# A change to a kernel

A Trainium2 kernel in raw Bass. Each change is traced through the code before it is run; then its result is given, and at the end why.

## The inputs

The reference program's inputs, by name, type and shape:

~~~text
L0_attn_x: float32 [4, 2048, 256]
L0_attn_W_qkv: float32 [256, 768]
L0_attn_b_qkv: float32 [768]
L0_attn_A_qkv: float32 [256, 8]
L0_attn_B_qkv: float32 [8, 768]
L0_attn_W_proj: float32 [256, 256]
L0_attn_b_proj: float32 [256]
L0_attn_A_proj: float32 [256, 8]
L0_attn_B_proj: float32 [8, 256]
L0_ffn_attn_mask: bool [1024, 1024]
L0_ffn_Wg: float32 [256, 16]
L0_ffn_Wq: float32 [16, 256, 64]
L0_ffn_bq: float32 [16, 64]
L0_ffn_Wkv: float32 [16, 256, 128]
L0_ffn_bkv: float32 [16, 128]
L0_ffn_Wo: float32 [16, 64, 256]
L0_ffn_bo: float32 [256]
L0_ffn_ln_g: float32 [256]
L0_ffn_ln_b: float32 [256]
L1_attn_Wqkv: float32 [768, 256]
L1_attn_bqkv: float32 [768]
L1_attn_Wout: float32 [256, 256]
L1_attn_bout: float32 [256]
L1_attn_proj: float32 [16, 16, 64]
L1_ffn_Wg: float32 [256, 16]
L1_ffn_bg: float32 [16]
L1_ffn_W1: float32 [16, 256, 1024]
L1_ffn_b1: float32 [16, 1024]
L1_ffn_W2: float32 [16, 1024, 256]
L1_ffn_b2: float32 [16, 256]
~~~

## The kernel

This version passes the check below. Parts that the changes do not touch are left out, as marked.

~~~python
from contextlib import ExitStack
import concourse.bass as bass
from concourse import mybir
F32 = mybir.dt.float32
BF16 = mybir.dt.bfloat16
I32 = mybir.dt.int32
ALU = mybir.AluOpType
ACT = mybir.ActivationFunctionType
AX = mybir.AxisListType.X
P = 128
B, N, C = 4, 2048, 256
TOK = B * N
H, D = 16, 16
CH = C // P
SUP = 512
TS = SUP // P
NS = TOK // SUP
HG = 4
NG = H // HG
HW = 32
KB = N // P
PARTS = 3
QROWS = (0, 0, 0, 1, 1, 2)
KROWS = (0, 1, 2, 0, 1, 0)
SR = 16 * len(QROWS)
SRM = SR + PARTS
# ... lines 27 to 32 stand in the diff
        self.sems = []
    def __enter__(self):
        return self
    def __exit__(self, *error):
# ... lines 37 to 40 left out
    def sb(self, name, shape, dt=F32):
        return self.ctx.enter_context(self.nc.sbuf_tensor(f"{self.tag}_{name}", list(shape), dt))
    def ps(self, name, shape, dt=F32):
        return self.ctx.enter_context(self.nc.psum_tensor(f"{self.tag}_{name}", list(shape), dt))
    def sem(self, name):
        self.sems.append(self.nc.alloc_semaphore(f"{self.tag}_{name}"))
        return self.sems[-1]
    def pool_dma_sem(self, name):
        return self.nc.alloc_semaphore(f"{self.tag}_{name}")
    def block(self):
        return self.ctx.enter_context(self.nc.Block())
def wait_alone(eng, semaphore, value):
    eng.wait_ge(semaphore, value)
    eng.nop(nofuse=True)
def identity(nc, pool, tile, ready):
    pool.memset(tile[:, :], 0.0).then_inc(ready, 1)
    pool.wait_ge(ready, 1)
    pool.affine_select(out=tile[:, :], in_=tile[:, :], compare_op=ALU.not_equal, fill=1.0, base=0,
                       pattern=[[-1, P]], channel_multiplier=1).then_inc(ready, 1)
def stage_qkv(nc, x, w, w_bias, a_t, b_up, q_parts, k_parts, v_rows):
    with Core(nc, "qkv") as m:
# ... lines 62 to 70 left out
        full = m.sb("full", [P, 2, SUP])
        rest = m.sb("rest", [P, 2, SUP])
        part = m.sb("part", [P, 4, PARTS, SUP], BF16)
# ... lines 74 to 78 left out
        const_in = m.sem("const_in")
        x_in = [m.pool_dma_sem(f"x_in{par}") for par in range(2)]
# ... lines 81 to 95 left out
        block = m.block()
        @block.sync
        def _(sp):
# ... lines 99 to 104 left out
            with sp.Fori(0, NS // 2) as i:
                for par in range(2):
                    t = 2 * i + par
                    for r in range(4):
                        dst = (q_parts if r < 2 else k_parts)[:, (r % 2) * P:(r % 2 + 1) * P, bass.ds(t * SUP, SUP)]
# ... lines 110 to 112 left out
                    dst = v_rows[bass.ds(t * SUP, SUP), :].rearrange("(j p) n -> p j n", p=P)
# ... lines 114 to 118 left out
        def _(pool):
            identity(nc, pool, ident, ident_ready)
            pool.memset(vout[:, :, :, :, D:HW], 0.0).then_inc(ones_set, 1)
            pool.wait_ge(ones_set, 1)
            pool.memset(vout[:, :, :, :, D:D + 1], 1.0).then_inc(ones_set, 1)
            for par in range(2):
                pool.dma_start(xin[:, par], x[par * SUP:(par + 1) * SUP, :].rearrange("(j p) c -> p j c", p=P)).then_inc(x_in[par], 16)
            with pool.Fori(1, NS // 2) as i:
                for par in range(2):
                    pool.wait_ge(xt_made, CH * (2 * i + par - 1))
                    rows = bass.ds((2 * i + par) * SUP, SUP)
                    pool.dma_start(xin[:, par], x[rows, :].rearrange("(j p) c -> p j c", p=P)).then_inc(x_in[par], 16)
        @block.tensor
        def _(pe):
# ... lines 133 to 174 left out
        def _(act):
            with act.Fori(0, NS // 2) as i:
                for par in range(2):
                    t = 2 * i + par
                    act.wait_ge(xt_made, CH * t + 1)
                    act.activation(xt[:, par, 0], pt[:, 0], ACT.Copy).then_inc(xt_read_a, 1)
                    for r in range(4):
                        act.wait_ge(qk_made, 4 * t + r + 1)
                        act.wait_ge(low_made, (4 * t + r - 1) if r >= 2 else 4 * t)
                        act.wait_ge(qk_out[r], 16 * t)
                        act.activation(full[:, r % 2], pq[:, r % 2], ACT.Identity, bias=bias_col[:, r:r + 1])
                        act.activation(part[:, r, 0], pq[:, r % 2], ACT.Identity,
                                       bias=bias_col[:, r:r + 1]).then_inc(qk_read, 1)
# ... lines 188 to 224 left out
def stage_attention(nc, q_parts, k_parts, v_rows, m_rows, ctx_out):
    with Core(nc, "att") as m:
# ... lines 227 to 267 left out
        PN, PK = N // NP, KB // NP
# ... lines 269 to 273 left out
        block = m.block()
# ... lines 275 to 453 left out
        def _(act):
# ... lines 455 to 474 left out
        def _(dve):
# ... lines 476 to 491 left out
            def step(n, k, one=True, two=True):
                if k < LAST_PIECES:
                    if one:
                        reduce(n + 1, k + AHEAD)
                        if k == LAST_PIECES - 1:
                            split(n + 1)
                elif two:
                    reduce(n + 2, k - LAST_PIECES)
                if k == LAST_PIECES + 1 and one:
                    dve.wait_ge(turned, n + 2)
                    if not (isinstance(n, int) and n == -1):
                        dve.wait_ge(m_stored, 16 * (n + 1))
                    dve.tensor_copy(mt[:, :], sm[0:PARTS * 16, 0, 0, 0:P // 2].bitcast(BF16)).then_inc(turn_read, 1)
# ... lines 505 to 516 left out
def stage_close(nc, tag, ctx_in, x, w, bias, x_out, xt_out, lora=None, gain=None, router=None, delta=0.0):
    with Core(nc, tag) as m:
        LNS = 3 if gain else 1
        RING = 4
        LAG = min(LNS + 2, RING)
# ... lines 522 to 538 left out
        xo_t = m.sb("xo_t", [P, 2, CH, SUP])
        tp = m.ps("tp", [P, 2, SUP])
        ta = m.ps("ta", [P, CH, SUP])
        OUT = 1 if router else 2
        to = m.ps("to", [P, OUT, SUP])
        py = m.ps("py", [P, 2, 2, C])
        if lora:
# ... lines 546 to 550 left out
        if gain:
            x1 = m.sb("x1", [P, RING, TS, C])
            s1 = m.sb("s1", [P, RING, TS, C])
# ... lines 554 to 563 stand in the diff
        lora_made = m.sem("lora_made")
        w_merged = m.sem("w_merged")
        c_in = [m.sem(f"c_in{par}") for par in range(2)]
        x_in = [m.sem(f"x_in{r}") for r in range(RING)]
# ... lines 568 to 583 left out
        gained = m.sem("gained")
        summed = m.sem("summed")
        xo_turned = m.sem("xo_turned")
# ... lines 587 to 596 stand in the diff
            with eng.Fori(1, NS // RING) as i:
                for r in range(RING):
                    step(RING * i + r, r)
            for t in range(NS, NS + LAG + (1 if router else 0)):
                step(t, t % RING)
        def live(u):
            return not isinstance(u, int) or 0 <= u < NS
        def wait(eng, semaphore, value):
            if not isinstance(value, int) or value > 0:
                eng.wait_ge(semaphore, value)
        @block.sync
        def _(sp):
            loads = [(w_in[:, :, :], w.rearrange("(c p) n -> p c n", p=P)), (bias_all[:, :], bias.partition_broadcast(P))]
            if lora:
                loads += [(at[:, :], lora[0]), (bu[:, :], lora[1])]
# ... lines 612 to 618 stand in the diff
                if live(t):
                    b, c = t // CPG, t % CPG
                    src = ctx_in[bass.ds(b * NG * P, NG * P), bass.ds(c * SUP, SUP)].rearrange("(g p) n -> p g n", p=P)
                    if not isinstance(t, int) or t > 1:
                        wait_alone(sp, turned, TS * (t - 1))
                    sp.dma_start(cin[:, r % 2], src).then_inc(c_in[r % 2], 16)
                    if not isinstance(t, int):
                        wait_alone(sp, z_made, 2 * (t - 3))
                    src = x[bass.ds(t * SUP, SUP), :]
                    sp.dma_start(xin[:, r], src.rearrange("(j p) c -> p j c", p=P)).then_inc(x_in[r], 16)
                u, ru = t - LAG, (r - LAG) % RING
                if live(u):
# ... lines 631 to 636 stand in the diff
        @block.gpsimd
        def _(pool):
            identity(nc, pool, ident, ident_ready)
            pool.wait_ge(ident_ready, 2)
# ... lines 641 to 646 stand in the diff
                    pool.tensor_tensor(xin[:, r], xin[:, r], bias_all[:, :].unsqueeze(1).to_broadcast([P, TS, C]),
                                       ALU.add).then_inc(x_biased, 1)
                u, ru = t - 3, (r - 3) % RING
                if gain and live(u):
                    pool.wait_ge(normed[1], TS * (u + 1))
                    pool.tensor_tensor(s1[:, ru], s1[:, ru], ln_g[:, :].unsqueeze(1).to_broadcast([P, TS, C]),
                                       ALU.mult).then_inc(scaled, 1)
# ... lines 654 to 660 stand in the diff
            pe.wait_ge(ident_ready, 2)
            if lora:
                for c in range(CH):
# ... lines 664 to 666 left out
            def turn_ctx(t, r, j):
                wait(pe, turn_read, TS * t + max(j - 1, 0))
# ... lines 669 to 671 left out
            def project(u, ru):
                pe.wait_ge(att_copied, CH * (u + 1))
                wait(pe, z_made, 2 * u)
                for j in range(TS):
                    for c in range(CH):
                        mm = pe.matmul(py[:, j // 2, j % 2], att_t[:, ru % 2, c, j * P:(j + 1) * P], wm[:, c],
# ... lines 678 to 680 left out
            def turn_att(t):
                pe.wait_ge(turn_read, TS * (t + 1))
                wait(pe, att_copied, CH * t)
# ... lines 684 to 687 left out
            def turn_out(u, ru):
                pe.wait_ge(normed[-1], TS * (u + 1))
                for c in range(CH):
                    wait(pe, xo_copied, CH * u + c + 1 - OUT if c or OUT == 1 else CH * u)
                    for j in range(TS):
                        mm = pe.transpose(to[:, c % OUT, j * P:(j + 1) * P], xo[:, ru, j, c * P:(c + 1) * P], ident[:, :])
# ... lines 694 to 704 stand in the diff
                    pe.wait_ge(c_in[r % 2], 16 * (t // 2 + 1))
                    turn_ctx(t, r, 0)
# ... lines 707 to 720 stand in the diff
            act.wait_ge(eps_set, 1)
            def deviation(q, u):
                act.wait_ge(mv_made[q], u + 1)
                act.activation(std[:, q], mv[:, q, :, 1], ACT.Sqrt, bias=eps[:, :]).then_inc(std_made[q], 1)
            def normalise(q, u, ru):
                src = (z, x1, s1)[q] if gain else z
                dst = (x1, s1, xo)[q] if gain else xo
                if q < LNS - 1:
                    wait(act, normed[-1], TS * (u + q - 2))
                else:
                    if not isinstance(u, int) or u >= RING:
                        act.wait_ge(xo_stored[ru], 16 * (u // RING))
                    wait(act, xo_turned, CH * (u + 1 + LNS - LAG))
                act.wait_ge(shift_made[q], u + 1)
                for j in range(TS):
                    act.activation(dst[:, ru, j], src[:, ru, j], ACT.Identity, bias=shift[:, q, j:j + 1],
                                   scale=rstd[:, q, j:j + 1]).then_inc(normed[q], 1)
            def copy_out(u, ru, c):
                if c == 0 and xt_out is not None:
                    if not isinstance(u, int) or u > 1:
                        act.wait_ge(xt_stored[ru % 2], 16 * (u // 2))
                if c == 0 and router:
                    wait(act, logit_made, u - 1)
                act.wait_ge(xo_turned, CH * u + c + 1)
                act.activation(xo_t[:, ru % 2, c], to[:, c % OUT], ACT.Copy).then_inc(xo_copied, 1)
            def step(t, r):
                u, ru = t - LAG, (r - LAG) % RING
                for q in reversed(range(1, LNS)):
# ... lines 749 to 772 stand in the diff
                    act.wait_ge(xt_stored[par], 16 * (NS // 2))
        @block.vector
        def _(dve):
            if lora:
                dve.wait_ge(const_in, CONSTS)
                dve.wait_ge(lora_made, 1)
                for c in range(CH):
                    v = dve.scalar_tensor_tensor(out=wm[:, c], in0=py[:, c, 0], scalar=2.0, in1=w_in[:, c],
                                                 op0=ALU.mult, op1=ALU.add)
                v.then_inc(w_merged, 1)
            def moments(q, u, ru):
# ... lines 784 to 787 left out
                else:
                    dve.wait_ge(gained, u + 1)
                    dve.tensor_tensor(s1[:, ru], s1[:, ru], x1[:, ru], ALU.add).then_inc(summed, 1)
                    dve.wait_ge(summed, u + 1)
                src = (z, x1, s1)[q] if gain else z
# ... lines 793 to 795 left out
                wait(dve, std_made[q], u)
# ... lines 797 to 800 left out
            def scale(q, u):
                wait(dve, normed[q], TS * u)
                dve.wait_ge(std_made[q], u + 1)
                dve.reciprocal(rstd[:, q], std[:, q]).then_inc(rstd_made[q], 1)
                dve.wait_ge(rstd_made[q], u + 1)
                dve.scalar_tensor_tensor(out=shift[:, q], in0=mv[:, q, :, 0], scalar=-1.0, in1=rstd[:, q],
                                         op0=ALU.mult, op1=ALU.mult).then_inc(shift_made[q], 1)
            def divide(t, j):
# ... lines 809 to 812 left out
                if delta:
                    dve.tensor_scalar(den[:, j], d, delta, None, ALU.add).then_inc(den_made, 1)
                    dve.wait_ge(den_made, u + 1)
                    d = den[:, j]
                dve.reciprocal(rec[:, j], d).then_inc(rec_made, 1)
                dve.wait_ge(rec_made, u + 1)
                if j == 0:
                    wait(dve, att_turned, CH * t)
                dve.tensor_tensor(att[:, j].rearrange("p (h d) -> p h d", d=D), heads[:, :, 0:D],
                                  rec[:, j].unsqueeze(2).to_broadcast([P, H, D]), ALU.mult).then_inc(turn_read, 1)
            def join(u, ru):
                wait(dve, normed[0], TS * (u - 3))
                dve.wait_ge(x_biased, u + 1)
# ... lines 826 to 831 stand in the diff
                        part(q, t - 2 - q, *lane)
                norm(moments, 2, (r - 4) % RING)
                for j in (0, 1):
                    if live(t):
                        divide(t, j)
                norm(scale, 2)
                norm(moments, 1, (r - 3) % RING)
                for j in (2, 3):
# ... lines 840 to 851 stand in the diff
        RH = P // D
        ident = m.sb("ident", [P, P])
        v_bias = m.sb("v_bias", [P, C])
        bias_col = m.sb("bias_col", [P, 2 * CH])
        w = m.sb("w", [P, CH, 3 * C])
        bd = m.sb("bd", [P, CH, RH * MF])
# ... lines 858 to 864 left out
        kf = m.sb("kf", [P, TS, CH, RH * MF])
# ... lines 866 to 875 left out
        cleared = m.pool_dma_sem("cleared")
        const_in = m.sem("const_in")
# ... lines 878 to 893 left out
        block = m.block()
        QK = 2 * CH
        PJ = QK + 2 * E2
        CONSTS = 16 * (3 + H)
        def load(sp, t):
            sp.dma_start(xt[:, :, :], xt_in[:, bass.ds(t * SUP, SUP)].rearrange("(c p) n -> p c n", p=P)).then_inc(xt_in_sem, 16)
        def store(sp, t):
            b, c = t // CPG, t % CPG
            sp.wait_ge(ctx_read, TS * (t + 1))
            dst = ctx_out[bass.ds(b * NG * P, NG * P), bass.ds(c * SUP, SUP)]
            sp.dma_start(dst.rearrange("(g p) n -> p g n", p=P), ob[:, :, :]).then_inc(stored, 16)
        @block.sync
        def _(sp):
            sp.dma_start(w[:, :, :], w_t.rearrange("(c p) n -> p c n", p=P)).then_inc(const_in, 16)
            sp.dma_start(v_bias[:, :], bias[2 * C:3 * C].partition_broadcast(P)).then_inc(const_in, 16)
            sp.dma_start(bias_col[:, :], bias[0:2 * C].rearrange("(r p) -> p r", p=P),
                         allow_slow_non_contiguous=True).then_inc(const_in, 16)
            sp.wait_ge(zeroed, 1)
            for h in range(H):
                r, k = h // RH, h % RH
                sp.dma_start(bd[D * k:D * (k + 1), r, MF * k:MF * (k + 1)], proj[h]).then_inc(const_in, 16)
            load(sp, 0)
            with sp.Fori(1, NS) as t:
                sp.wait_ge(v_made, TS // 2 * t)
                load(sp, t)
                store(sp, t - 1)
            store(sp, NS - 1)
            sp.wait_ge(stored, 16 * NS)
        @block.gpsimd
        def _(pool):
# ... lines 924 to 929 left out
            pool.affine_select(out=mask[:, :], in_=mask[:, :], compare_op=ALU.is_ge, fill=0.0, base=0,
                               pattern=[[1, P]], channel_multiplier=-1).then_inc(zeroed, 1)
# ... lines 932 to 940 left out
            for k in range(4):
                dst = buf[k * TOK // 4:(k + 1) * TOK // 4, :].rearrange("(p j) c -> p (j c)", p=P)
# ... lines 943 to 946 left out
        def _(pe):
# ... lines 948 to 994 left out
            def delta(b, t, j):
# ... lines 996 to 1037 left out
        def _(act):
# ... lines 1039 to 1047 left out
            with act.Fori(0, NS) as t:
# ... lines 1049 to 1056 left out
                for j in range(TS):
# ... lines 1058 to 1060 left out
                    act.activation(ob[:, :, j * P:(j + 1) * P], oc[:, :, :], ACT.Copy).then_inc(ctx_read, 1)
        @block.vector
        def _(dve):
            dve.wait_ge(const_in, CONSTS)
# ... lines 1065 to 1067 left out
            def values(t, jj):
                dve.wait_ge(v_made, TS // 2 * t + jj + 1)
                src = pa[:, jj, 0:HG].rearrange("p k (s d) -> p (k s) d", d=D).rearrange("p (j h) d -> p j h d", h=H)
                dve.tensor_tensor(vv[:, 2 * jj:2 * jj + 2, :, 0:D], src, all_tiles, ALU.add).then_inc(v_read, 1)
            def masked(t, j, q):
# ... lines 1073 to 1075 left out
                for k in range(2):
                    part = slice(HG * k, HG * (k + 1))
                    dve.tensor_tensor(aw[:, q, part], pa[:, q, part], all_heads, ALU.mult).then_inc(aw_masked, 1)
            def advance(b, t, j):
# ... lines 1080 to 1082 left out
                for odd in range(2):
                    rows, cols = slice(MF * odd, MF * (odd + 1)), slice(HW * odd, HW * (odd + 1))
                    dve.tensor_tensor(state[rows, :, cols], pd[rows, :, cols], state[rows, :, cols],
                                      ALU.add).then_inc(state_made, 1)
            with dve.Fori(0, B) as b:
# ... lines 1088 to 1090 left out
                with dve.Fori(0, CPG) as s:
# ... lines 1092 to 1094 left out
                    for e in range(E2):
                        dve.wait_ge(pj_read, PJ * t + QK + e + 1)
                        for odd in range(2):
                            rows = slice(MF * odd, MF * (odd + 1))
# ... lines 1099 to 1101 left out
                    masked(t, 0, 1)
                    for j in range(TS):
                        if j + 1 < TS:
                            masked(t, j + 1, 0)
# ... lines 1106 to 1234 stand in the diff
        b1s = m.sb("b1s", [P, NE, FB])
        b2s = m.sb("b2s", [P, 2, C])
        xs = m.sb("xs", [P, 2, TS, C])
        w1s = m.sb("w1s", [P, 2, CH, FF])
        w2s = m.sb("w2s", [P, 2, FB, C])
        xt = m.sb("xt", [P, 2, CH, SUP])
        hid = m.sb("hid", [P, 2, FB, SUP])
        ys = m.sb("ys", [P, 2, TS, C])
        pt = m.ps("pt", [P, CH, SUP])
        ph = m.ps("ph", [P, 4, SUP])
        py = m.ps("py", [P, 2, 2, C])
        ident_ready = m.sem("ident_ready")
        const_in = m.sem("const_in")
        x_in = [m.sem(f"x_in{par}") for par in range(2)]
# ... lines 1249 to 1256 left out
        block = m.block()
        @block.sync
        def _(sp):
            def load(e, par):
                sp.dma_start(xs[:, par], buf[bass.ds(e * CAP, CAP), :].rearrange("(j p) c -> p j c", p=P)).then_inc(x_in[par], 16)
                for dst, src in ((w1s, w1), (w2s, w2)):
                    block_rows = src[bass.ds(e, 1)].rearrange("a (c p) n -> p (a c) n", p=P)
                    sp.dma_start(dst[:, par], block_rows).then_inc(w_in[par], 16)
                sp.dma_start(b2s[:, par], b2[bass.ds(e, 1), :].to_broadcast([P, C])).then_inc(w_in[par], 16)
            def store(e, par):
                sp.wait_ge(y_read, 2 * (e + 1))
                dst = y[bass.ds(e * CAP, CAP), :].rearrange("(j p) c -> p j c", p=P)
                sp.dma_start(dst, ys[:, par]).then_inc(stored[par], 16)
            sp.dma_start(b1s[:, :, :], b1_t).then_inc(const_in, 16)
# ... lines 1271 to 1281 left out
            for par in range(2):
                sp.wait_ge(stored[par], 16 * (NE // 2))
        @block.gpsimd
        def _(pool):
            identity(nc, pool, ident, ident_ready)
        @block.tensor
        def _(pe):
# ... lines 1289 to 1324 left out
        def _(act):
            act.wait_ge(const_in, 16)
            with act.Fori(0, NE // 2) as i:
                for par in range(2):
                    e = 2 * i + par
                    act.wait_ge(turned, CH * e + 1)
                    act.activation(xt[:, par, 0], pt[:, 0], ACT.Copy).then_inc(turn_read, 1)
                    act.wait_ge(turned, CH * e + 2)
                    act.activation(xt[:, par, 1], pt[:, 1], ACT.Copy).then_inc(turn_read, 1)
                    for f in range(0, FB, 2):
                        act.wait_ge(hid_made, FB * e + f + 1)
                        bias = b1s[:, bass.ds(e, 1), f:f + 1].rearrange("p a b -> p (a b)")
                        act.activation(hid[:, par, f], ph[:, f % 4], ACT.Relu, bias=bias).then_inc(hid_read[0], 1)
        @block.vector
        def _(dve):
            dve.wait_ge(const_in, 16)
            with dve.Fori(0, NE // 2) as i:
                for par in range(2):
                    e = 2 * i + par
                    for f in range(1, FB, 2):
                        dve.wait_ge(hid_made, FB * e + f + 1)
                        bias = b1s[:, bass.ds(e, 1), f:f + 1].rearrange("p a b -> p (a b)")
                        dve.tensor_scalar(hid[:, par, f], ph[:, f % 4], bias, 0.0, ALU.add, ALU.max).then_inc(hid_read[1], 1)
                    dve.wait_ge(stored[par], 16 * i)
                    dve.wait_ge(w_in[par], 48 * (i + 1))
                    for k in range(2):
                        dve.wait_ge(y_made, 2 * e + k + 1)
                        dve.tensor_tensor(ys[:, par, 2 * k:2 * k + 2], py[:, k], b2s[:, par].unsqueeze(1).to_broadcast([P, 2, C]),
                                          ALU.add).then_inc(y_read, 1)
def stage_combine(nc, x, y, slots, gates, out):
    with Core(nc, "comb") as m:
        RING = 4
        xs = m.sb("xs", [P, RING, TS, C])
# ... lines 1358 to 1366 left out
        x_in = [m.sem(f"x_in{r}") for r in range(RING)]
# ... lines 1368 to 1377 left out
        block = m.block()
        @block.sync
        def _(sp):
            def load(t, r):
                src = x[bass.ds(t * SUP, SUP), :]
                sp.dma_start(xs[:, r], src.rearrange("(j p) c -> p j c", p=P)).then_inc(x_in[r], 16)
            def store(t, r):
                sp.wait_ge(normed, TS * (t + 1))
                dst = out[bass.ds(t * SUP, SUP), :].rearrange("(j p) c -> p j c", p=P)
# ... lines 1387 to 1398 left out
        def _(pool):
            pool.memset(eps[:, :], LN_EPS).then_inc(eps_set, 1)
            for t in range(NS):
                r = t % RING
                pool.wait_ge(cleared, t + 1)
                for j in range(TS):
                    n = t * TS + j
                    pool.indirect_dma_start(ys[:, r, j], None, y, bass.IndirectOffsetOnAxis(ap=slots[:, n:n + 1], axis=0),
                                            bounds_check=TOK - 1, oob_is_err=False).then_inc(y_in[r], 16)
        @block.scalar
        def _(act):
# ... lines 1410 to 1430 left out
        def _(dve):
            def add(t, r):
# ... lines 1433 to 1449 left out
            def scale(t, r):
# ... lines 1451 to 1453 left out
                dve.reciprocal(rstd[:, r % 2], std[:, r % 2]).then_inc(rstd_made, 1)
                dve.wait_ge(rstd_made, t + 1)
                dve.scalar_tensor_tensor(out=shift[:, r % 2], in0=mv[:, r % 2, :, 0], scalar=-1.0, in1=rstd[:, r % 2],
                                         op0=ALU.mult, op1=ALU.mult).then_inc(shift_made, 1)
# ... lines 1458 to 1468 left out
def build(nc, a, out):
    def scratch(name, shape, dt=F32):
        return nc.dram_tensor(name, list(shape), dt, kind="Internal").ap()
    q_parts = scratch("q_parts", (PARTS, C, TOK), BF16)
    k_parts = scratch("k_parts", (PARTS, C, TOK), BF16)
    v_rows = scratch("v_rows", (TOK, H * HW))
# ... lines 1475 to 1477 left out
    x_1 = scratch("x_1", (TOK, C))
    x_1t = scratch("x_1t", (C, TOK))
    x_2 = scratch("x_2", (TOK, C))
    buf = scratch("buf", (TOK, C))
    y = scratch("y", (TOK, C))
    x_0 = a["L0_attn_x"].rearrange("b n c -> (b n) c")
    stage_qkv(nc, x_0, a["L0_attn_W_qkv"], a["L0_attn_b_qkv"], a["A_qkv_t"], a["L0_attn_B_qkv"], q_parts, k_parts, v_rows)
    stage_attention(nc, q_parts, k_parts, v_rows, m_rows, ctx_0)
    stage_close(nc, "close0", ctx_0, x_0, a["L0_attn_W_proj"], a["L0_attn_b_proj"], x_1, x_1t,
# ... lines 1487 to 1499 stand in the diff
    import numpy as _np
    import concourse.bacc as _bacc
    from concourse.bass_utils import run_bass_kernel_spmd as _run
# ... lines 1503 to 1507 left out
    a["b1_t"] = a.pop("L1_ffn_b1").reshape(NE, FB, P).transpose(2, 0, 1)
# ... lines 1509 to 1512 left out
    for k, v in a.items():
        arrays[k] = _np.ascontiguousarray(v)
        aps[k] = nc.dram_tensor(k, v.shape, mybir.dt.from_np(v.dtype), kind="ExternalInput").ap()
# ... lines 1516 to 1519 left out
~~~

## The check

Each version is built for the chip and then run in the instruction-level simulator with its race detector on. The run must end, and the outputs must be finite and agree with the reference within bounds. A version can fail by a data race, a semaphore race, a deadlock, NaN or inf, wrong values, a read of memory that it has not written, or a refusal by the build. The simulator fills memory that was never written with NaN and refuses most reads of bytes that still belong to an earlier tile.

## Change 1, to the kernel above

~~~diff
--- before.py
+++ after.py
@@ -27,6 +27,11 @@
 NC = B * NG * (N // SUP)
 CPG = N // SUP
 LN_EPS = 1e-5
+MF = 64
+NE, FF = 16, 1024
+CAP = -(-TOK // NE)
+NT = TOK // P
+FB = FF // P
 class Core:
     def __init__(self, nc, tag):
         self.nc, self.tag, self.ctx = nc, tag, ExitStack()
@@ -554,10 +559,28 @@
             ln_g = m.sb("ln_g", [P, C])
             ln_b = m.sb("ln_b", [P, C])
         if router:
-            w_g, logits = router
-            E = w_g.shape[1]
-            wg = m.sb("wg", [P, CH, E])
-            pl = m.ps("pl", [P, TS, E])
+            w_g, b_g, slots, gates, buf = router
+            SKIP = 2 * TOK
+            wg = m.sb("wg", [P, CH, NE])
+            bg = m.sb("bg", [P, NE])
+            e_id = m.sb("e_id", [P, NE], I32)
+            e_low = m.sb("e_low", [P, NE])
+            every = m.sb("every", [P, P], BF16)
+            before = m.sb("before", [P, P], BF16)
+            lg = m.sb("lg", [P, 2, TS, NE])
+            top = m.sb("top", [P, TS])
+            ex = m.sb("ex", [P, TS, NE])
+            cand = m.sb("cand", [P, TS, NE])
+            low = m.sb("low", [P, 2, TS])
+            hot = m.sb("hot", [P, 2, TS, NE])
+            hotb = m.sb("hotb", [P, 2, TS, NE], BF16)
+            run = m.sb("run", [P, 2, TS, NE])
+            place = m.sb("place", [P, TS, NE])
+            mine = m.sb("mine", [P, TS])
+            full = m.sb("full", [P, TS])
+            row = m.sb("row", [P, TS])
+            xs = m.sb("xs", [P, RING, TS, C])
+            pl = m.ps("pl", [P, 3, TS, NE])
         ident_ready = m.sem("ident_ready")
         eps_set = m.sem("eps_set")
         const_in = m.sem("const_in")
@@ -587,10 +610,23 @@
         xo_copied = m.sem("xo_copied")
         logit_made = m.sem("logit_made")
         logit_read = m.sem("logit_read")
+        if router:
+            const_set = m.sem("const_set")
+            run_set = m.sem("run_set")
+            chosen = m.sem("chosen")
+            placed = m.sem("placed")
+            shifted = m.sem("shifted")
+            ex_made = m.sem("ex_made")
+            hot_made = m.sem("hot_made")
+            counted = m.sem("counted")
+            count_read = m.sem("count_read")
+            slots_made = m.sem("slots_made")
+            xs_in = [m.sem(f"xs_in{r}") for r in range(RING)]
+            sent = [m.pool_dma_sem(f"sent{r}") for r in range(RING)]
         xo_stored = [m.sem(f"xo_stored{r}") for r in range(RING)]
         xt_stored = [m.sem(f"xt_stored{par}") for par in range(2)]
         block = m.block()
-        CONSTS = 16 * (2 + (2 if lora else 0) + (2 if gain else 0) + (1 if router else 0))
+        CONSTS = 16 * (2 + (2 if lora else 0) + (2 if gain else 0) + (2 if router else 0))
         def steps(eng, step):
             for t in range(RING):
                 step(t, t)
@@ -612,7 +648,7 @@
             if gain:
                 loads += [(ln_g[:, :], gain[0].partition_broadcast(P)), (ln_b[:, :], gain[1].partition_broadcast(P))]
             if router:
-                loads += [(wg[:, :, :], w_g.rearrange("(c p) n -> p c n", p=P))]
+                loads += [(wg[:, :, :], w_g.rearrange("(c p) n -> p c n", p=P)), (bg[:, :], b_g.partition_broadcast(P))]
             for dst, src in loads:
                 sp.dma_start(dst, src).then_inc(const_in, 16)
             def step(t, r):
@@ -631,6 +667,13 @@
                     wait_alone(sp, normed[-1], TS * (u + 1))
                     dst = x_out[bass.ds(u * SUP, SUP), :].rearrange("(j p) c -> p j c", p=P)
                     sp.dma_start(dst, xo[:, ru]).then_inc(xo_stored[ru], 16)
+                v, rv = u - 1, (ru - 1) % RING
+                if router and live(v):
+                    wait_alone(sp, xo_stored[rv], 16 * (v // RING + 1))
+                    if not isinstance(v, int) or v >= RING:
+                        wait_alone(sp, sent[rv], 16 * TS * (v // RING))
+                    src = x_out[bass.ds(v * SUP, SUP), :].rearrange("(j p) c -> p j c", p=P)
+                    sp.dma_start(xs[:, rv], src).then_inc(xs_in[rv], 16)
             steps(sp, step)
             for r in range(RING):
                 sp.wait_ge(xo_stored[r], 16 * (NS // RING))
@@ -641,6 +684,14 @@
             pool.memset(eps[:, :], LN_EPS).then_inc(eps_set, 1)
             pool.wait_ge(eps_set, 1)
             pool.wait_ge(const_in, CONSTS)
+            if router:
+                pool.iota(e_id[:, :], pattern=[[1, NE]], base=-NE, channel_multiplier=0).then_inc(const_set, 1)
+                pool.wait_ge(const_set, 1)
+                pool.tensor_copy(e_low[:, :], e_id[:, :]).then_inc(const_set, 1)
+                pool.memset(every[:, :], 1.0).then_inc(const_set, 1)
+                pool.wait_ge(const_set, 3)
+                pool.affine_select(out=before[:, :], in_=every[:, :], compare_op=ALU.is_ge, fill=0.0, base=-1,
+                                   pattern=[[1, P]], channel_multiplier=-1).then_inc(const_set, 1)
             def step(t, r):
                 if live(t):
                     pool.wait_ge(x_in[r], 16 * (t // RING + 1))
@@ -654,7 +705,22 @@
                     pool.wait_ge(scaled, u + 1)
                     pool.tensor_tensor(s1[:, ru], s1[:, ru], ln_b[:, :].unsqueeze(1).to_broadcast([P, TS, C]),
                                        ALU.add).then_inc(gained, 1)
-            steps(pool, step)
+            if not router:
+                steps(pool, step)
+            else:
+                for t in range(NS + LAG + 1):
+                    step(t, t % RING)
+                    v = t - LAG - 1
+                    if live(v):
+                        pool.wait_ge(slots_made, v + 1)
+                        pool.wait_ge(xs_in[v % RING], 16 * (v // RING + 1))
+                        for j in range(TS):
+                            n = v * TS + j
+                            pool.indirect_dma_start(buf, bass.IndirectOffsetOnAxis(ap=slots[:, n:n + 1], axis=0),
+                                                    xs[:, v % RING, j], None, bounds_check=TOK - 1,
+                                                    oob_is_err=False).then_inc(sent[v % RING], 16)
+                for r in range(RING):
+                    pool.wait_ge(sent[r], 16 * TS * (NS // RING))
         @block.tensor
         def _(pe):
             pe.wait_ge(const_in, CONSTS)
@@ -694,11 +760,17 @@
                     mm.then_inc(xo_turned, 1)
             def route(u, ru):
                 pe.wait_ge(xo_copied, CH * (u + 1))
-                wait(pe, logit_read, u)
+                wait(pe, count_read, u)
                 for j in range(TS):
                     for c in range(CH):
-                        mm = pe.matmul(pl[:, j], xo_t[:, ru % 2, c, j * P:(j + 1) * P], wg[:, c], start=(c == 0), stop=(c == CH - 1))
+                        mm = pe.matmul(pl[:, 0, j], xo_t[:, ru % 2, c, j * P:(j + 1) * P], wg[:, c], start=(c == 0), stop=(c == CH - 1))
                 mm.then_inc(logit_made, 1)
+            def count(v, rv):
+                pe.wait_ge(hot_made, v + 1)
+                for k, ones in enumerate((before, every)):
+                    mm = pe.matmul(pl[:, 1 + k].rearrange("p j e -> p (j e)"), ones[:, :],
+                                   hotb[:, rv % 2].rearrange("p j e -> p (j e)"), start=True, stop=True)
+                mm.then_inc(counted, 1)
             def step(t, r):
                 u, ru = t - LAG, (r - LAG) % RING
                 if live(t):
@@ -707,14 +779,20 @@
                     turn_ctx(t, r, 1)
                 if live(t - 1):
                     project(t - 1, (r - 1) % RING)
+                if router and live(u - 1):
+                    route(u - 1, (ru - 1) % RING)
+                if router and live(u):
+                    turn_out(u, ru)
                 if live(t):
                     turn_ctx(t, r, 2)
                     turn_ctx(t, r, 3)
                     turn_att(t)
-                if live(u):
+                if router and live(u - 1):
+                    count(u - 1, (ru - 1) % RING)
+                if not router and live(u):
                     turn_out(u, ru)
-                if router and live(u - 1):
-                    route(u - 1, (ru - 1) % RING)
+            if router:
+                pe.wait_ge(const_set, 4)
             steps(pe, step)
         @block.scalar
         def _(act):
@@ -749,24 +827,28 @@
                     if live(t - 2 - q):
                         deviation(q, t - 2 - q)
                         normalise(q, t - 2 - q, (r - 2 - q) % RING)
+                if router and live(u):
+                    copy_out(u, ru, 0)
+                    copy_out(u, ru, 1)
                 if live(t):
                     wait(act, y_made, 2 * (t - 1))
                     for c in range(CH):
                         act.wait_ge(att_turned, CH * t + c + 1)
                         act.activation(att_t[:, r % 2, c], ta[:, c], ACT.Copy).then_inc(att_copied, 1)
-                if live(u):
+                if live(u) and not router:
                     copy_out(u, ru, 0)
                     copy_out(u, ru, 1)
                 if live(t - 2):
                     deviation(0, t - 2)
                     normalise(0, t - 2, (r - 2) % RING)
+                if router and live(u - 1):
+                    act.wait_ge(shifted, u)
+                    wait(act, slots_made, u - 1)
+                    act.activation(ex[:, :, :], lg[:, (ru - 1) % 2], ACT.Exp).then_inc(ex_made, 1)
                 if live(u) and xt_out is not None:
                     wait_alone(act, xo_copied, CH * (u + 1))
                     dst = xt_out[:, bass.ds(u * SUP, SUP)].rearrange("(c p) n -> p c n", p=P)
                     act.dma_start(dst, xo_t[:, ru % 2]).then_inc(xt_stored[ru % 2], 16)
-                if live(u - 1) and router:
-                    act.wait_ge(logit_made, u)
-                    act.activation(logits[:, bass.ds((u - 1) * TS, TS), :], pl[:, :, :], ACT.Copy).then_inc(logit_read, 1)
             steps(act, step)
             if xt_out is not None:
                 for par in range(2):
@@ -826,6 +908,51 @@
                 for k in range(2):
                     dve.wait_ge(y_made, 2 * u + k + 1)
                     dve.tensor_tensor(z[:, ru, 2 * k:2 * k + 2], py[:, k], xin[:, ru, 2 * k:2 * k + 2], ALU.add).then_inc(z_made, 1)
+            CHOOSE, PLACE = 5, TS + 6
+            def link(instruction, semaphore, value):
+                instruction.then_inc(semaphore, 1)
+                wait_alone(dve, semaphore, value)
+            def by_tile(a):
+                return a.unsqueeze(2).to_broadcast([P, TS, NE])
+            all_e = e_low[:, :].unsqueeze(1).to_broadcast([P, TS, NE]) if router else None
+            def choose(u, ru):
+                q = ru % 2
+                dve.wait_ge(logit_made, u + 1)
+                dve.tensor_tensor(lg[:, q], pl[:, 0], bg[:, :].unsqueeze(1).to_broadcast([P, TS, NE]), ALU.add).then_inc(logit_read, 1)
+                dve.wait_ge(logit_read, u + 1)
+                link(dve.tensor_reduce(top[:, :], lg[:, q], AX, ALU.max), chosen, CHOOSE * u + 1)
+                dve.tensor_tensor(lg[:, q], lg[:, q], by_tile(top[:, :]), ALU.subtract).then_inc(shifted, 1)
+                dve.wait_ge(shifted, u + 1)
+                link(dve.scalar_tensor_tensor(out=cand[:, :, :], in0=lg[:, q], scalar=0.0, in1=all_e,
+                                              op0=ALU.is_equal, op1=ALU.mult), chosen, CHOOSE * u + 2)
+                link(dve.tensor_reduce(low[:, q], cand[:, :, :], AX, ALU.min), chosen, CHOOSE * u + 3)
+                link(dve.tensor_tensor(hot[:, q], all_e, by_tile(low[:, q]), ALU.is_equal), chosen, CHOOSE * u + 4)
+                dve.tensor_copy(hotb[:, q], hot[:, q]).then_inc(hot_made, 1)
+                dve.wait_ge(hot_made, u + 1)
+                link(dve.tensor_scalar(low[:, q], low[:, q], float(NE), float(CAP), ALU.add, ALU.mult), chosen, CHOOSE * u + 5)
+            def assign(v, rv):
+                q, here = rv % 2, bass.ds(v * TS, TS)
+                dve.wait_ge(counted, v + 1)
+                n = PLACE * v
+                for j in range(TS):
+                    dst = run[:, q, j + 1] if j + 1 < TS else run[:, 1 - q, 0]
+                    link(dve.tensor_tensor(dst, run[:, q, j], pl[:, 2, j], ALU.add), placed, n + j + 1)
+                n = n + TS
+                dve.tensor_tensor(place[:, :, :], run[:, q], pl[:, 1], ALU.add).then_inc(count_read, 1)
+                dve.wait_ge(count_read, v + 1)
+                link(dve.tensor_tensor(place[:, :, :], place[:, :, :], hot[:, q], ALU.mult), placed, n + 1)
+                link(dve.tensor_reduce(mine[:, :], place[:, :, :], AX, ALU.add), placed, n + 2)
+                link(dve.tensor_scalar(full[:, :], mine[:, :], float(CAP), float(SKIP), ALU.is_ge, ALU.mult), placed, n + 3)
+                link(dve.tensor_tensor(row[:, :], low[:, q], mine[:, :], ALU.add), placed, n + 4)
+                dve.wait_ge(ex_made, v + 1)
+                link(dve.tensor_reduce(top[:, :], ex[:, :, :], AX, ALU.add), placed, n + 5)
+                link(dve.reciprocal(gates[:, here], top[:, :]), placed, n + 6)
+                dve.tensor_tensor(slots[:, here], row[:, :], full[:, :], ALU.add).then_inc(slots_made, 1)
+            if router:
+                dve.wait_ge(const_in, CONSTS)
+                dve.wait_ge(const_set, 4)
+                dve.memset(run[:, 0, 0], 0.0).then_inc(run_set, 1)
+                dve.wait_ge(run_set, 1)
             def step(t, r):
                 def norm(part, q, *lane):
                     if q < LNS and live(t - 2 - q):
@@ -840,12 +967,16 @@
                     if live(t):
                         divide(t, j)
                 norm(scale, 1)
+                v, rv = t - LAG - 1, (r - LAG - 1) % RING
+                if router and live(v):
+                    choose(v, rv)
                 norm(moments, 0, (r - 2) % RING)
                 if live(t - 1):
                     join(t - 1, (r - 1) % RING)
                 norm(scale, 0)
+                if router and live(v):
+                    assign(v, rv)
             steps(dve, step)
-MF = 64
 def stage_linear(nc, xt_in, w_t, bias, proj, ctx_out, buf):
     with Core(nc, "lin") as m:
         E2 = H // 2
@@ -1106,129 +1237,6 @@
                         advance(b, t, j)
                         if j + 1 < TS:
                             masked(t, j + 1, 1)
-NE, FF = 16, 1024
-CAP = -(-TOK // NE)
-NT = TOK // P
-FB = FF // P
-def stage_route(nc, logits, bias, slots, gates):
-    with Core(nc, "route") as m:
-        SKIP = 2 * TOK
-        bg = m.sb("bg", [P, NE])
-        e_id = m.sb("e_id", [P, NE], I32)
-        e_low = m.sb("e_low", [P, NE])
-        ones = m.sb("ones", [P, NT])
-        lg = m.sb("lg", [P, NT, NE])
-        top = m.sb("top", [P, NT])
-        ex = m.sb("ex", [P, NT, NE])
-        cand = m.sb("cand", [P, NT, NE])
-        low = m.sb("low", [P, NT])
-        hot = m.sb("hot", [P, NT, NE])
-        hotb = m.sb("hotb", [P, NT, NE], BF16)
-        before = m.sb("before", [P, P], BF16)
-        every = m.sb("every", [P, P], BF16)
-        run = m.sb("run", [P, NT, NE])
-        place = m.sb("place", [P, NT])
-        full = m.sb("full", [P, NT])
-        row = m.sb("row", [P, NT])
-        pre = m.ps("pre", [P, NT, NE])
-        tot = m.ps("tot", [P, NT, NE])
-        bg_in = m.sem("bg_in")
-        const_set = m.sem("const_set")
-        link_sem = m.sem("link")
-        shifted = m.sem("shifted")
-        ex_made = m.sem("ex_made")
-        hot_made = m.sem("hot_made")
-        counted = m.sem("counted")
-        block = m.block()
-        @block.sync
-        def _(sp):
-            sp.dma_start(bg[:, :], bias.partition_broadcast(P)).then_inc(bg_in, 16)
-        @block.gpsimd
-        def _(pool):
-            pool.iota(e_id[:, :], pattern=[[1, NE]], base=-NE, channel_multiplier=0).then_inc(const_set, 1)
-            pool.wait_ge(const_set, 1)
-            pool.tensor_copy(e_low[:, :], e_id[:, :]).then_inc(const_set, 1)
-            pool.memset(ones[:, :], 1.0).then_inc(const_set, 1)
-            pool.memset(every[:, :], 1.0).then_inc(const_set, 1)
-            pool.wait_ge(const_set, 4)
-            pool.affine_select(out=before[:, :], in_=every[:, :], compare_op=ALU.is_ge, fill=0.0, base=-1,
-                               pattern=[[1, P]], channel_multiplier=-1).then_inc(const_set, 1)
-        @block.tensor
-        def _(pe):
-            pe.wait_ge(const_set, 5)
-            pe.wait_ge(hot_made, 1)
-            for k in range(2):
-                part = slice(k * NT // 2, (k + 1) * NT // 2)
-                moving = hotb[:, part].rearrange("p t e -> p (t e)")
-                pe.matmul(pre[:, part].rearrange("p t e -> p (t e)"), before[:, :], moving, start=True, stop=True)
-                mm = pe.matmul(tot[:, part].rearrange("p t e -> p (t e)"), every[:, :], moving, start=True, stop=True)
-            mm.then_inc(counted, 1)
-        @block.scalar
-        def _(act):
-            act.wait_ge(shifted, 1)
-            act.activation(ex[:, :, :], lg[:, :, :], ACT.Exp).then_inc(ex_made, 1)
-        @block.vector
-        def _(dve):
-            links = [0]
-            def link(instruction):
-                links[0] += 1
-                instruction.then_inc(link_sem, 1)
-                dve.wait_ge(link_sem, links[0])
-            def by_tile(a):
-                return a[:, :].unsqueeze(2).to_broadcast([P, NT, NE])
-            dve.wait_ge(bg_in, 16)
-            dve.wait_ge(const_set, 5)
-            link(dve.tensor_tensor(lg[:, :, :], logits[:, :, :], bg[:, :].unsqueeze(1).to_broadcast([P, NT, NE]), ALU.add))
-            link(dve.tensor_reduce(top[:, :], lg[:, :, :], AX, ALU.max))
-            dve.tensor_tensor(lg[:, :, :], lg[:, :, :], by_tile(top), ALU.subtract).then_inc(shifted, 1)
-            dve.wait_ge(shifted, 1)
-            link(dve.scalar_tensor_tensor(out=cand[:, :, :], in0=lg[:, :, :], scalar=0.0,
-                                          in1=e_low[:, :].unsqueeze(1).to_broadcast([P, NT, NE]),
-                                          op0=ALU.is_equal, op1=ALU.mult))
-            link(dve.tensor_reduce(low[:, :], cand[:, :, :], AX, ALU.min))
-            link(dve.tensor_tensor(hot[:, :, :], e_low[:, :].unsqueeze(1).to_broadcast([P, NT, NE]), by_tile(low), ALU.is_equal))
-            dve.tensor_copy(hotb[:, :, :], hot[:, :, :]).then_inc(hot_made, 1)
-            dve.wait_ge(ex_made, 1)
-            link(dve.tensor_reduce(top[:, :], ex[:, :, :], AX, ALU.add))
-            link(dve.reciprocal(gates[:, :], top[:, :]))
-            dve.wait_ge(counted, 1)
-            for e in range(NE):
-                v = dve.tensor_tensor_scan(run[:, :, e], ones[:, :], tot[:, :, e], 0.0, ALU.mult, ALU.add)
-            link(v)
-            link(dve.tensor_tensor(run[:, :, :], run[:, :, :], tot[:, :, :], ALU.subtract))
-            link(dve.tensor_tensor(run[:, :, :], run[:, :, :], pre[:, :, :], ALU.add))
-            link(dve.tensor_tensor(run[:, :, :], run[:, :, :], hot[:, :, :], ALU.mult))
-            link(dve.tensor_reduce(place[:, :], run[:, :, :], AX, ALU.add))
-            link(dve.tensor_scalar(full[:, :], place[:, :], float(CAP), float(SKIP), ALU.is_ge, ALU.mult))
-            link(dve.tensor_scalar(row[:, :], low[:, :], float(NE), float(CAP), ALU.add, ALU.mult))
-            link(dve.tensor_tensor(row[:, :], row[:, :], place[:, :], ALU.add))
-            link(dve.tensor_tensor(slots[:, :], row[:, :], full[:, :], ALU.add))
-def stage_dispatch(nc, x, slots, buf):
-    with Core(nc, "disp") as m:
-        RING = 4
-        xs = m.sb("xs", [P, RING, TS, C])
-        x_in = [m.sem(f"x_in{r}") for r in range(RING)]
-        sent = [m.pool_dma_sem(f"sent{r}") for r in range(RING)]
-        block = m.block()
-        @block.sync
-        def _(sp):
-            with sp.Fori(0, NS // RING) as i:
-                for r in range(RING):
-                    sp.wait_ge(sent[r], 16 * TS * i)
-                    src = x[bass.ds((RING * i + r) * SUP, SUP), :]
-                    sp.dma_start(xs[:, r], src.rearrange("(j p) c -> p j c", p=P)).then_inc(x_in[r], 16)
-        @block.gpsimd
-        def _(pool):
-            for t in range(NS):
-                r = t % RING
-                pool.wait_ge(x_in[r], 16 * (t // RING + 1))
-                for j in range(TS):
-                    n = t * TS + j
-                    pool.indirect_dma_start(buf, bass.IndirectOffsetOnAxis(ap=slots[:, n:n + 1], axis=0),
-                                            xs[:, r, j], None, bounds_check=TOK - 1,
-                                            oob_is_err=False).then_inc(sent[r], 16)
-            for r in range(RING):
-                pool.wait_ge(sent[r], 16 * TS * (NS // RING))
 def stage_experts(nc, buf, w1, b1_t, w2, b2, y):
     with Core(nc, "exp") as m:
         ident = m.sb("ident", [P, P])
@@ -1487,13 +1495,10 @@
                 lora=(a["A_proj_t"], a["L0_attn_B_proj"]), gain=(a["L0_ffn_ln_g"], a["L0_ffn_ln_b"]))
     stage_linear(nc, x_1t, a["Wqkv_t"], a["L1_attn_bqkv"], a["L1_attn_proj"], ctx_1, buf)
     with Core(nc, "moe") as m:
-        logits = m.sb("logits", [P, NT, NE])
         slots = m.sb("slots", [P, NT], mybir.dt.uint32)
         gates = m.sb("gates", [P, NT])
         stage_close(nc, "close1", ctx_1, x_1, a["Wout_t"], a["L1_attn_bout"], x_2, None,
-                    router=(a["L1_ffn_Wg"], logits), delta=1e-6)
-        stage_route(nc, logits, a["L1_ffn_bg"], slots, gates)
-        stage_dispatch(nc, x_2, slots, buf)
+                    router=(a["L1_ffn_Wg"], a["L1_ffn_bg"], slots, gates, buf), delta=1e-6)
         stage_experts(nc, buf, a["L1_ffn_W1"], a["b1_t"], a["L1_ffn_W2"], a["L1_ffn_b2"], y)
         stage_combine(nc, x_2, y, slots, gates, out.rearrange("b n c -> (b n) c"))
 def kernel(**inputs):
~~~

### Trace

**Step 1. Hunks.**
- Constants `MF, NE, FF, CAP, NT, FB` move to the top.
- Router tiles: SBUF `bg, e_id, e_low, every, before, lg, top, ex, cand, low, hot, hotb, run, place, mine, full, row, xs`; PSUM `pl` becomes `[P, 3, TS, NE]`.
- Router semaphores are added; `CONSTS` counts two router loads.
- SP loads `bg`, and reloads `x_out` tiles into `xs`.
- Pool builds constants; its loop is unrolled with the scatter inside.
- PE: `route` writes `pl[:, 0]`, `count` writes `pl[:, 1]` and `pl[:, 2]`; step order changes.
- ACT: `copy_out` moves earlier, `Exp` replaces the logits copy.
- DVE: `choose` and `assign` are added.
- `stage_route` and `stage_dispatch` go; the call changes.

**Step 2. Names and constants.** The moved constants need only `TOK` and `P`, defined above, and each other. With NS = 16, TS = 4: NT = 64, CAP = 512. The router `loads` list has 4 entries and `CONSTS` is 16 * (2 + 2) = 64; these agree. For close0 `router` is None, and `all_e` becomes None without reading `e_low`.

**Step 3. PSUM space and sharing.** In close1: `tp` 2 banks, `ta` 2, `to` 1 (OUT = 1), `py` 4 KiB = 2, `pl` 3*4*16*4 = 768 bytes = 1. The total is 8 of 8. Every part of `pl` is in one bank, and the Trainium skill's PSUM page says an engine pair on the same bank and quadrant collides even at disjoint columns. Can PE write while DVE reads?
- `route(v)` does `wait(pe, count_read, u)`, so `assign(v-1)` has read `pl[:, 2]` (each read linked) and `pl[:, 1]`.
- `choose(v)` reads `pl[:, 0]` after `logit_made`; `count(v)` waits `hot_made >= v + 1`, which follows the wait on `logit_read`.
- `assign(v)` reads after `counted >= v + 1`.

The bank alternates strictly between PE and DVE. The start flag clears bits over the whole bank, but in `route` each j finishes c = 0, 1 before the next j starts, and `count` has only single-matmul groups. No partial sum is open when bits are cleared.

**Step 4. Constants on Pool.** `iota` gives 1, waited; copy and memset give 3, waited; `affine_select` gives 4. PE and DVE wait for 4. `every`, `before` and `e_low` are written before use. `before` and `hotb` are both BF16, an equal pair of operands for the matmul; the counts are small integers, accumulated in FP32.

**Step 5. Deadlock, start.** LNS = 1, LAG = 3. At t = 3, u = 0, `turn_out(0)` needs normed 4, which ACT gave at step 2 through `normalise(0, 0)`. For c = 0 it waits `xo_copied` 0, for c = 1 it waits 1, which ACT gives by `copy_out(0, 0)`. Both engines moved this pair ahead of the attention turn: ACT does not stand at `att_turned` while PE stands at `xo_copied`. At t = 4, v = 0: `route(0)` needs `xo_copied` 2, from ACT step 3.

**Step 6. Deadlock, middle, t = 9 (u = 6, v = 5).**
- PE: ctx 0 and 1, `project(8)` (att_copied 18 from ACT step 8, z_made 16 from DVE step 8), `route(5)` (xo_copied 12, count_read 5 from DVE step 8), `turn_out(6)`, ctx 2 and 3, `turn_att(9)`, `count(5)` with hot_made 6.
- DVE: divides, `choose(5)` on logit_made 6, `moments(0, 7)`, `join(8)`, `scale(0, 7)`, `assign(5)` on counted 6 and ex_made 6.
- ACT: `copy_out(6)` waits logit_made 5 (route(4), step 8), then attention copies, `deviation(0, 7)` and `normalise(0, 7)`, then `Exp` on shifted 6 and slots_made 5.

Does `assign(5)` meet ACT stuck in `normalise(0, 7)`? That needs `scale(0, 7)`, issued before `assign`, and `xo_turned >= 2*(7 - 1) = 12`, turned at PE step 8. `count(5)` needs only `choose(5)`, whose preceding divides use contexts PE turned before `count`. There is no cycle.

**Step 7. Deadlock through SP and Pool.** SP step 9: loads, store u = 6 on normed 28 (ACT step 8), then v = 5: `xo_stored[1] >= 32`, `sent[1] >= 64`. The latter is Pool's scatter of tile 1, in its step 5, needing `slots_made` 2 and `xs_in[1]` 16. Pool step 9 biases tile 9 before waiting on `slots_made` 6, while DVE step 9 needs x_biased 9, tiles 0 to 8. No waiting loop closes. Last trip t = 19: v = 15 gives xs_in[3] 64 and a final `sent` of 16*4*4 = 256, matching four tiles of four scatters.

**Step 8. DRAM and DMA order.** The DMA page says same-queue DMAs are not ordered and only the full completion count proves data landed. The reload of `x_out` waits `xo_stored[rv]` at 16*(v//4 + 1), full for tile v. Can another DMA fill that count early? The next increment on that semaphore is tile v + 4, issued later by SP. `xs_in[rv]` increments again only after `sent[rv]` is full, which Pool can cause only after its wait on `xs_in`. Four scatters share `sent[r]`, but only their total is awaited, and tile v's scatters wait behind SP's wait for v - 4.

**Step 9. SBUF reuse.**
- `lg[q]`: `choose(v+2)` follows `assign(v)`, which waited ex_made v + 1.
- `hotb[q]`: read by `count(v)`; `assign(v)` waited on `counted`.
- `ex`: `Exp(v)` waits slots_made v, after the reduce that read it.
- `run[1-q, 0]`: its last reader, `place` in `assign(v-1)`, was waited by `count_read`.
- `slots`: Pool reads columns 4v to 4v+3 after slots_made v + 1; DVE then writes other columns.
- `row` and `full` are read by the `slots` add without a DVE wait. Their next writes come one step later, after `choose(v+1)` has waited on several later DVE results; the FIFO engine has finished the reads.

**Step 10. Same-engine read after write on DVE.** The Vector page warns that the drain does not protect it. `lg` is waited through `logit_read`, then `shifted`; `top, cand, low, hot` by links; `place` through `count_read` and `placed`; `row` and `full` by n + 4 and n + 3. Per call `chosen` rises 5 = CHOOSE and `placed` 4 + 6 = PLACE, so v = 1 starts at 11. `run[0, 0]` is set and waited before v = 0, where q = 0.

**Step 11. Values.** `run[q, j]` is the exclusive total before tile j, and j = 3 writes the carry into the other half, read when q flips. `place` adds the strict-lower count, times `hot`, summed: the same position as the old scan gave. `low` becomes (e - 16 + 16)*512 only after `hot` used it. Gates are the reciprocal of the exp sum over shifted logits. Token order n*128 + p matches the `(j p)` view of `xs`.

**Step 12. The removed stages.** The `buf` clear is in `stage_linear`, an earlier stage; part of its wait code is left out. Pool drains all `sent` before `stage_experts`. Growth in SBUF is near 20 KiB against rings of 16 KiB tiles, small beside the space.

**Step 13. Weighing.** No place followed to a failure. The riskiest access is PE and DVE sharing the single `pl` bank, closed by `wait(pe, count_read, u)` together with `pe.wait_ge(hot_made, v + 1)`. The remaining risk is in unprinted lines and in the many symbolic wait values on DVE. The forecast is that the version passes.

Verdict before the run: it passes the check (chance of passing: 84 in 100).

### Result

The version passed the check.

## Why change 1 passed

A near version failed with a data race:

~~~text
PsumBankConflict: PSUM bank conflict (core 0): DVE READ(close1_pl) and the earlier PE WRITE(close1_pl) both use PSUM bank 7, partitions 0-31, and nothing orders them: the earlier instruction is PE instruction #17154 and engine DVE is only synchronized with PE instructions through #17146.
Prior Instruction I-8259 :  PE Matmult out=[dt.float32@close1_pl_set+48:[[192, 128], [1, 16]]] in=[dt.float32@close1_wg_set+16:[[32, 128], [1, 16]], dt.float32@close1_xo_t_set+1920:[[2048, 128], [1, 128]]] start_tensor_calc=False stop_tensor_calc=True tile_size=(128, 128) tile_position=(0, 0)  update:S[close1_logit_made]++1
[cut]
~~~

From that version to this one (the hunks that bear on the fault; 4 others are left out):

~~~diff
--- before.py
+++ after.py
@@ -760,5 +761,5 @@
             def route(u, ru):
                 pe.wait_ge(xo_copied, CH * (u + 1))
-                wait(pe, logit_read, u)
+                wait(pe, count_read, u)
                 for j in range(TS):
                     for c in range(CH):
@@ -767,5 +768,4 @@
             def count(v, rv):
                 pe.wait_ge(hot_made, v + 1)
-                wait(pe, count_read, v)
                 for k, ones in enumerate((before, every)):
                     mm = pe.matmul(pl[:, 1 + k].rearrange("p j e -> p (j e)"), ones[:, :],
@@ -781,5 +781,5 @@
                     project(t - 1, (r - 1) % RING)
                 if router and live(u - 1):
-                    count(u - 1, (ru - 1) % RING)
+                    route(u - 1, (ru - 1) % RING)
                 if router and live(u):
                     turn_out(u, ru)
@@ -788,6 +788,6 @@
                     turn_ctx(t, r, 3)
                     turn_att(t)
-                if router and live(u):
-                    route(u, ru)
+                if router and live(u - 1):
+                    count(u - 1, (ru - 1) % RING)
                 if not router and live(u):
                     turn_out(u, ru)
@@ -969,13 +968,13 @@
                         divide(t, j)
                 norm(scale, 1)
+                v, rv = t - LAG - 1, (r - LAG - 1) % RING
+                if router and live(v):
+                    choose(v, rv)
                 norm(moments, 0, (r - 2) % RING)
                 if live(t - 1):
                     join(t - 1, (r - 1) % RING)
                 norm(scale, 0)
-                u, ru = t - LAG, (r - LAG) % RING
-                if router and live(u - 1):
-                    assign(u - 1, (ru - 1) % RING)
-                if router and live(u):
-                    choose(u, ru)
+                if router and live(v):
+                    assign(v, rv)
             steps(dve, step)
 def stage_linear(nc, xt_in, w_t, bias, proj, ctx_out, buf):
~~~

The weak place is the one bank that holds all of `pl`. PE writes `pl[:, 0]` in `route` and `pl[:, 1]`, `pl[:, 2]` in `count`, while DVE reads them in `choose` and `assign`. The Trainium skill's PSUM page decides the case: two engines in one bank and quadrant collide even at disjoint columns, and the checker's message applies the same rule.

Here `wait(pe, count_read, u)` holds `route(v+1)` until `assign(v)` has finished its `place` add from `pl[:, 1]`. The linked reads of `pl[:, 2]` come before it. `pe.wait_ge(hot_made, v + 1)` then holds `count(v)` until `choose(v)` has read the logits.

The near version waited only for `logit_read` in `route(u)`, and PE issued it after `count(u-1)` with no wait for `assign(u-1)`. DVE ran `assign(u-1)` before `choose(u)`, whose `logit_made` wait would have ordered the pair. The message's PE write is at `close1_pl_set+48`, j = 3 of `pl[:, 0]`, and increments `close1_logit_made`: the last matmul of a `route`. DVE was synchronised only through #17146, eight before #17154, as many as one `route` issues. The DVE instruction is cut from the message; it is likely a `pl` read in `assign`.

The trace in hindsight. The forecast was right. Step 3 decided it: it put every part of `pl` in one bank and held the PE writes of `route` and `count` behind the DVE reads with `count_read` and `hot_made`, the pair step 13 named as riskiest. Recounted: 2 + 2 + 1 + 2 + 1 = 8 banks, 768 bytes for `pl`, and the values at t = 9 (18, 16, 12, 28) hold. One size in step 12 is false: near 20 KiB is the sum of the new tiles, while the change also frees the 4 KiB of `logits`, so the net growth is near 15 KiB. Step 12 also rested partly on left-out lines for the clear of `buf`, and its space judgement had no total. The pass settles both for the build and the simulator. It also settles the deadlock question of steps 5 to 7 there; no run on a chip is shown.

To carry over. When a change puts results of several matmul groups into one PSUM bank and quadrant, check that each PE write waits for the last DVE read of every part of that bank and quadrant, not only of the columns it overwrites.
